# A change to a kernel

A Trainium2 kernel in Tile for eight cores. Each change is traced through the code before it is run; then its result is given, and at the end why.

## The inputs

From the reference program:

~~~python
kernel_name = 'mk_perceiver_d1_seqx_r4_47c91e'
~~~

The reference program's inputs, by name, type and shape, before any split over the cores:

~~~text
x: bfloat16 [64, 32, 512]
ctx_1024: bfloat16 [64, 257, 256]
L0_xattn_Wq: bfloat16 [512, 2048]
L0_xattn_Wk: bfloat16 [256, 2048]
L0_xattn_Wv: bfloat16 [256, 2048]
L0_xattn_Wo: bfloat16 [2048, 512]
L0_xattn_gq: bfloat16 [128]
L0_xattn_gk: bfloat16 [128]
L0_attn_key: bfloat16 [2, 512, 512]
L0_attn_value: bfloat16 [2, 512, 512]
L0_attn_Wqkv: bfloat16 [1536, 512]
L0_attn_Wproj: bfloat16 [512, 512]
L0_attn_bproj: bfloat16 [512]
L0_ffn_gate_w: bfloat16 [8, 512]
L0_ffn_gate_b: bfloat16 [8]
L0_ffn_bias: bfloat16 [8]
L0_ffn_w1: bfloat16 [8, 352, 512]
L0_ffn_b1: bfloat16 [8, 352]
L0_ffn_w2: bfloat16 [8, 512, 352]
L0_ffn_b2: bfloat16 [8, 512]
~~~

## The kernel

This version passes the check below.

~~~python
import concourse.bass as bass
from concourse import mybir
from concourse.masks import make_identity
from concourse.kernels.custom_comms.mesh import (
    tile_mesh_allgather_device,
    tile_mesh_alltoall_device,
)
F32 = mybir.dt.float32
BF = mybir.dt.bfloat16
I32 = mybir.dt.int32
AF = mybir.ActivationFunctionType
OP = mybir.AluOpType
AX = mybir.AxisListType
ET = mybir.EngineType
GROUPS = [list(range(8))]
BIG = 3.0e38
def input_shard_spec():
    return {}
def kernel(tc, ins, outs):
    nc = tc.nc
    P = 128
    NB, SQ, T, C, D, H = 8, 32, 257, 256, 512, 16
    EPS = 1e-5
    x, ctx = ins["x"], ins["ctx_1024"]
    out = outs[0]
    ORDERED = {ET.PE, ET.Activation, ET.DVE, ET.SP, ET.Pool}
    with (
        tc.sbuf_pool(name="const", bufs=1) as cpool,
        tc.sbuf_pool(name="wts", bufs=1) as wpool,
        tc.sbuf_pool(name="act", bufs=1) as apool,
        tc.sbuf_pool(name="work", bufs=2) as work,
        tc.sbuf_pool(name="small", bufs=5) as small,
        tc.psum_pool(name="psk", bufs=3) as psk,
        tc.psum_pool(name="psm", bufs=2) as psm,
        tc.manual_schedule(engines=ORDERED),
    ):
        wk = wpool.tile([P, 2, 2048], BF, name="wk", tag="s8")
        wq = wpool.tile([P, 4, 2048], BF, name="wq", tag="s1")
        qs = wpool.tile([P, H, 256], BF, name="qs", tag="s2b")
        sqq = wpool.tile([P, NB, H, SQ], BF, name="sqq", tag="s2c")
        wpp = wpool.tile([P, 2, 4, 512], BF, name="wpp", tag="s2a")
        wpn = apool.tile([P, 4, 512], BF, name="wpn", tag="oT")
        wp = wpool.tile([P, 2, 4, 4, P], BF, name="wp")
        ctxn = wpool.tile([P, NB, 2, C], BF, name="ctxn", tag="cn")
        ctx3 = wpool.tile([P, NB, C], BF, name="ctx3")
        wv = wpool.tile([P, 2, 2048], BF, name="wv")
        xs = apool.tile([P, 2, D], BF, name="xs")
        sm = cpool.tile([16, 896], BF, name="sm")
        smT = cpool.tile([P, 7, 16], BF, name="smT")
        gcol = cpool.tile([P, 2], BF, name="gcol")
        ident = cpool.tile([P, P], BF, name="ident")
        ones = cpool.tile([P, 32], BF, name="ones")
        bp = wpool.tile([P, D], BF, name="bp")
        b2p = wpool.tile([P, D], BF, name="b2p")
        gb = wpool.tile([P, 2, 8], BF, name="gb")
        gbs = wpool.tile([P, 8], F32, name="gbs")
        gqk = cpool.tile([P, 1], F32, name="gqk")
        def bases(eng):
            pid = eng.partition_id()
            par = pid // 4
            quad = pid % 4
            return [par * 16 + quad * 4, quad * 4 - par * 16 + 17]
        ctxf = ctx[:, :, :].rearrange("b t c -> (b t) c")
        ctxr = ctx[:, :, :].rearrange("(i r) t c -> r i t c", r=32)
        xf_ = x[:, :, :].rearrange("b q d -> (b q) d")
        def pos(b):
            t, p = b // 4, b % 4
            i = p // 2 if t == 0 else 1 - p // 2
            return t, p, i, p % 2
        OFF = [0] * 4 + [15] * 4
        ctxTt = {}
        def load_ctxT(b):
            t, p, i, cl = pos(b)
            ctxTt[b] = wpool.tile([P, 2, 272], BF, name="ctxT", bufs=4)
            r0 = (base[cl] + (32 * i + 2 * t)) * T - OFF[b]
            nc.sync.dma_start_transpose(out=ctxTt[b][:], in_=ctxf[bass.ds(r0, 272), :])
        def cT(b, cc):
            return ctxTt[b][:, cc, OFF[b] : OFF[b] + T]
        def load_xs(b, eng, bs):
            t, p, i, cl = pos(b)
            r0 = (bs[cl] + (32 * i + 2 * t)) * SQ
            eng.dma_start(out=xs[32 * p : 32 * p + 32, t, :], in_=xf_[bass.ds(r0, 32), :])
        def sidx(b):
            t, p, i, cl = pos(b)
            return 4 * t + 2 * i + cl
        def load_ctxn(t):
            for b in range(4 * t, 4 * t + 4):
                t, p, i, cl = pos(b)
                nc.sync.dma_start(
                    out=ctxn[:, b, :, :],
                    in_=ctxr[bass.ds(base[cl] + 2 * t, 1), i, 0:256, :].rearrange("o (k p) c -> p (o k) c", p=P),
                )
            for cl in range(2):
                nc.sync.dma_start(
                    out=ctx3[0:1, 4 * t : 4 * t + 4, :].rearrange("p (i l) c -> p l i c", l=2)[:, cl],
                    in_=ctxr[bass.ds(base[cl] + 2 * t, 1), :, 256, :],
                )
        wkv = ins["L0_xattn_Wk"][:, :].rearrange("(k p) n -> p k n", p=P)
        wqv = ins["L0_xattn_Wq"][:, :].rearrange("(k p) n -> p k n", p=P)
        def load_wk(eng, j):
            eng.dma_start(out=wk[:, :, 512 * j : 512 * j + 512], in_=wkv[:, :, 512 * j : 512 * j + 512])
        load_wk(nc.scalar, 0)
        nc.scalar.preload_act_table_set("natural_log_exp_and_others")
        base = bases(nc.sync)
        load_ctxT(0)
        for j in range(1, 4):
            load_wk(nc.sync, j)
        for b in range(2):
            load_xs(b, nc.sync, base)
        load_ctxT(1)
        make_identity(nc, ident[:])
        pbase = bases(nc.gpsimd)
        for b in (4, 5, 6, 7, 2, 3):
            load_xs(b, nc.gpsimd, pbase)
        nc.vector.memset(sm[:], 0.0)
        nc.vector.memset(ones[:], 1.0)
        eps_t = cpool.tile([P, 1], F32, name="eps")
        nc.vector.memset(eps_t[:], EPS)
        for i, nm_ in enumerate(("L0_xattn_gq", "L0_xattn_gk")):
            nc.scalar.dma_start(out=gcol[:, i : i + 1], in_=ins[nm_][:].unsqueeze(1))
        def LSM():
            nc.sync.dma_start(out=sm[0:8, 0:512], in_=ins["L0_ffn_gate_w"][:, :])
            nc.sync.dma_start(out=sm[0:8, 512:768], in_=ins["L0_ffn_b1"][:, 0:256])
            nc.sync.dma_start(out=sm[0:8, 768:896], in_=ins["L0_ffn_b1"][:, 224:352])
        def LSMT():
            nc.sync.dma_start_transpose(out=smT[:], in_=sm[:])
        for j in range(4):
            nc.sync.dma_start(out=wq[:, :, 512 * j : 512 * j + 512], in_=wqv[:, :, 512 * j : 512 * j + 512])
        load_ctxT(2)
        load_ctxT(3)
        nc.sync.dma_start(
            out=wpn[:], in_=ins["L0_attn_Wproj"][:, :].rearrange("(a p) n -> p a n", p=P)
        )
        NPB = 2
        pbuf = [apool.tile([P, 4, 384], BF, name=f"pbuf{i}") for i in range(NPB)]
        for i in range(NPB):
            nc.vector.memset(pbuf[i][:, :, 256:384], 0.0)
        nc.vector.memset(b2p[:], 0.0)
        nc.vector.memset(ctx3[:], 0.0)
        def MS():
            for t in range(2):
                nc.gpsimd.memset(a2i[t][:], 0.0)
            nc.gpsimd.memset(combp[:], 0.0)
        warm = psm.tile([P, P], F32, name="warm", tag="m")
        for _ in range(30):
            nc.tensor.matmul(warm[:], lhsT=ident[:], rhs=ident[:], start=True, stop=True)
        sqt, rkt, mnt, smt = {}, {}, {}, {}
        st = {}
        def rsqrt(v, eng):
            y = small.tile([P, 1], F32, name="nry")
            if eng == "act":
                nc.scalar.activation(out=y[:], in_=v, func=AF.Ln, bias=eps_t[:], scale=1.0)
                nc.scalar.activation(out=y[:], in_=y[:], func=AF.Exp, scale=-0.5)
                return y
            a = small.tile([P, 1], F32, name="nra")
            n = small.tile([P, 1], F32, name="nrn")
            t = small.tile([P, 1], F32, name="nrt")
            nc.vector.tensor_scalar(out=a[:], in0=v, scalar1=EPS, scalar2=None, op0=OP.add)
            nc.vector.tensor_scalar(
                out=t[:].bitcast(I32), in0=a[:].bitcast(I32), scalar1=1, scalar2=None,
                op0=OP.logical_shift_right,
            )
            nc.vector.tensor_scalar(out=n[:], in0=a[:], scalar1=-0.5, scalar2=None, op0=OP.mult)
            nc.vector.tensor_scalar(
                out=y[:].bitcast(I32), in0=t[:].bitcast(I32), scalar1=-1.0, scalar2=float(0x5F3759DF),
                op0=OP.mult, op1=OP.add,
            )
            for _ in range(2):
                nc.vector.scalar_tensor_tensor(
                    out=t[:], in0=y[:], scalar=n[:], in1=y[:], op0=OP.mult, op1=OP.mult
                )
                nc.vector.scalar_tensor_tensor(
                    out=y[:], in0=t[:], scalar=1.5, in1=y[:], op0=OP.add, op1=OP.mult
                )
            return y
        def transpose_half(dst, src, eng):
            tp = psm.tile([P, 4, P], BF, name="tp", tag="m")
            for k in range(4):
                nc.tensor.transpose(tp[:, k, :], src[:, k * P : (k + 1) * P], ident[:])
            if eng == "act":
                nc.scalar.copy(out=dst, in_=tp[:])
            else:
                nc.vector.tensor_copy(out=dst, in_=tp[:])
        kbt = {}
        def K(b, hp):
            if hp == 0:
                kbt[b] = apool.tile([P, H, T], BF, name=f"kb{b}", tag=f"kb{b % 3}")
            if hp % 2 == 0:
                sqt[b, hp // 2] = work.tile([P, 4, T], BF, name="sq", bufs=4)
            sq = sqt[b, hp // 2]
            kp = psk.tile([P, 2, 512], F32, name="kp", tag="k")
            for i in range(2):
                h = 2 * hp + i
                for cc in range(2):
                    nc.tensor.matmul(
                        kp[:, i, 0:T], lhsT=wk[:, cc, h * P : (h + 1) * P], rhs=cT(b, cc),
                        start=(cc == 0), stop=(cc == 1),
                    )
            kd = kbt[b][:, 2 * hp : 2 * hp + 2, :]
            if hp in ((0, 4) if b < 7 else (0, 3, 4)):
                nc.vector.tensor_copy(out=kd, in_=kp[:, :, 0:T])
            else:
                nc.scalar.copy(out=kd, in_=kp[:, :, 0:T])
            dst = sq[:, 2 * (hp % 2) : 2 * (hp % 2) + 2, :]
            eng = nc.gpsimd if hp % 2 == 0 and not (b == NB - 1 and hp == 6) else nc.vector
            eng.tensor_tensor(out=dst, in0=kd, in1=kd, op=OP.mult)
        def S(b, gp):
            ss = psk.tile([P, 2, 512], F32, name="ss", tag="k")
            for i in range(2):
                sq = sqt.pop((b, 2 * gp + i))
                for j in range(4):
                    nc.tensor.matmul(
                        ss[32 * j : 32 * j + 32, i, 0:T], lhsT=ones[:, 0:32], rhs=sq[:, j, :],
                        start=True, stop=True, tile_position=(0, 32 * j),
                    )
            rk = work.tile([P, 2, T], F32, name="rk", bufs=5)
            nc.scalar.activation(out=rk[:], in_=ss[:, :, 0:T], func=AF.Ln, bias=eps_t[:], scale=1.0 / 128.0)
            st["rk", b, gp] = rk
            for i in range(2):
                rkt[b, 2 * gp + i] = rk[:, i, :]
        def S2(b, gp):
            rk = st["rk", b, gp]
            nc.scalar.activation(out=rk[:], in_=rk[:], func=AF.Exp, scale=-0.5)
        def Cc(b, g):
            if b == NB - 1:
                if g % 2 == 0:
                    st["sp7"] = psk.tile([P, 2, 512], F32, name="sp7", tag="k")
                sp = st["sp7"][:, g % 2, :]
            else:
                sp = psm.tile([P, 512], F32, name="sp", tag="m")[:]
            for j in range(4):
                h = 4 * g + j
                nc.tensor.matmul(
                    sp[32 * j : 32 * j + 32, 0:T], lhsT=qs[:, h, b * SQ : (b + 1) * SQ], rhs=kbt[b][:, h, :],
                    start=True, stop=True, tile_position=(0, 32 * j),
                )
            if g == 0:
                mnt[b] = small.tile([P, 4], F32, name="mn", bufs=4)
                smt[b] = small.tile([P, 4], F32, name="sme", bufs=4)
            st["sp", b, g] = sp
            if b < NB - 1:
                Cr(b, g)
        def Cr(b, g):
            sp = st["sp", b, g]
            rk = rkt[b, g]
            nc.vector.tensor_tensor_reduce(
                out=rk, in0=sp[:, 0:T], in1=rk, scale=rq[:, b * 4 + g : b * 4 + g + 1], scalar=-BIG,
                op0=OP.mult, op1=OP.max, accum_out=mnt[b][:, g : g + 1],
            )
            if g % 2 == 1 or b == NB - 1:
                m2 = mnt[b][:, g - 1 : g + 1] if b < NB - 1 else mnt[b][:, g : g + 1]
                nc.vector.tensor_scalar(out=m2, in0=m2, scalar1=-1.0, scalar2=None, op0=OP.mult)
        def E(b, g):
            rk = rkt.pop((b, g))
            pb_ = pbuf[b % NPB]
            nc.scalar.activation(
                out=pb_[:, g, 0:T], in_=rk, func=AF.Exp, bias=mnt[b][:, g : g + 1], scale=1.0,
                accum_out=smt[b][:, g : g + 1],
            )
        def F(b, g2):
            pb_ = pbuf[b % NPB]
            s2 = smt[b][:, 2 * g2 : 2 * g2 + 2]
            nc.vector.reciprocal(out=s2, in_=s2)
            for g in (2 * g2, 2 * g2 + 1):
                nc.vector.tensor_scalar(
                    out=pb_[:, g, 0:258], in0=pb_[:, g, 0:258], scalar1=smt[b][:, g : g + 1], scalar2=None,
                    op0=OP.mult,
                )
        pTt, avTt = {}, {}
        def Tr(b, parts=(0, 1, 2, 3)):
            if b not in pTt:
                pTt[b] = work.tile([P, 12, P], BF, name="pT")
            lo, hi = parts[0], parts[-1] + 1
            nc.sync.dma_start_transpose(
                out=pTt[b][:, 3 * lo : 3 * hi, :], in_=pbuf[b % NPB][:, lo:hi, :].rearrange("p g t -> p (g t)")
            )
        def TrP(g2):
            if g2 == 0:
                pTt[7] = work.tile([P, 12, P], BF, name="pT")
                st["tpP"] = psk.tile([P, 16, P], BF, name="tpP", tag="k")
            tpP = st["tpP"]
            for i in range(6):
                g, c = 2 * g2 + i // 3, i % 3
                nc.tensor.transpose(
                    tpP[:, 8 * g2 + i, :], pbuf[7 % NPB][:, g, c * P : (c + 1) * P], ident[:]
                )
        def TrPe(g2):
            tpP = st["tpP"]
            cp = nc.vector.tensor_copy if g2 == 0 else nc.scalar.copy
            cp(out=pTt[7][:, 6 * g2 : 6 * g2 + 6, :], in_=tpP[:, 8 * g2 : 8 * g2 + 6, :])
        def V(b, cc):
            if b % 4 == 0 and cc == 0:
                avTt[b // 4] = apool.tile([P, 2, H, P], BF, name="avT")
            avT = avTt[b // 4]
            pTv = pTt[b][:].rearrange("p (g c) n -> p g c n", c=3)
            if b == NB - 1:
                if cc == 0:
                    st["avp"] = psk.tile([P, 2, 512], F32, name="avp7", tag="k")
                ap_ = st["avp"][:, cc, :]
            else:
                ap_ = psm.tile([P, 512], F32, name="avp", tag="m")[:]
            for ch in range(3):
                lw = ctxn[:, b, ch, cc * P : (cc + 1) * P] if ch < 2 else ctx3[:, sidx(b), cc * P : (cc + 1) * P]
                nc.tensor.matmul(
                    ap_.rearrange("p (g n) -> p g n", g=4), lhsT=lw, rhs=pTv[:, :, ch, :],
                    start=(ch == 0), stop=(ch == 2),
                )
            st["avq", b, cc] = ap_
            if b < 5:
                Ve(b, cc)
        def Ve(b, cc):
            avT, ap_ = avTt[b // 4], st["avq", b, cc]
            cp = nc.scalar.copy if b == NB - 1 and cc == 0 else nc.vector.tensor_copy
            cp(
                out=avT[:, cc, :, (b % 4) * SQ : (b % 4 + 1) * SQ],
                in_=ap_.rearrange("p (h q) -> p h q", h=H),
            )
        xT = work.tile([P, 4, 256], BF, name="xT", tag="t2", bufs=3)
        rq = apool.tile([P, 32], F32, name="rq")
        def LN1(t):
            st_ = small.tile([P, 6], F32, name="lnst")
            nc.vector.bn_stats(out=st_[:], in_=xs[:, t, :])
            mv = small.tile([P, 2], F32, name="lnmv")
            nc.vector.bn_aggr(out=mv[:], in_=st_[:])
            st["mv1", t] = mv
        def LN1b(t):
            mv = st["mv1", t]
            rs = rsqrt(mv[:, 1:2], "act")
            xn = work.tile([P, D], BF, name="xn", tag="t1", bufs=5)
            nc.vector.tensor_scalar(
                out=xn[:], in0=xs[:, t, :], scalar1=mv[:, 0:1], scalar2=rs[:], op0=OP.subtract, op1=OP.mult
            )
            st["ln1", t] = xn
        def LT1(t):
            transpose_half(xT[:, :, t * P : (t + 1) * P], st["ln1", t], "dve")
        def GQK():
            nc.vector.tensor_scalar(
                out=gqk[:], in0=gcol[:, 0:1], scalar1=float(128.0**-0.5), scalar2=None, op0=OP.mult
            )
            nc.vector.tensor_tensor(out=gqk[:], in0=gqk[:], in1=gcol[:, 1:2], op=OP.mult)
        def Q(hp):
            qp_ = psm.tile([P, 2, 256], F32, name="qps", tag="m")
            for i in range(2):
                h = 2 * hp + i
                for k in range(4):
                    nc.tensor.matmul(
                        qp_[:, i, :], lhsT=wq[:, k, h * P : (h + 1) * P], rhs=xT[:, k, :],
                        start=(k == 0), stop=(k == 3),
                    )
            nc.scalar.copy(out=qs[:, 2 * hp : 2 * hp + 2, :], in_=qp_[:])
            src = qs[:, 2 * hp : 2 * hp + 2, :].rearrange("p h (b q) -> p h b q", b=NB)
            nc.vector.tensor_tensor(
                out=sqq[:, :, 2 * hp : 2 * hp + 2, :].rearrange("p b h q -> p h b q"),
                in0=src, in1=src, op=OP.mult,
            )
            nc.vector.tensor_scalar(
                out=qs[:, 2 * hp : 2 * hp + 2, :], in0=qs[:, 2 * hp : 2 * hp + 2, :], scalar1=gqk[:],
                scalar2=None, op0=OP.mult,
            )
        def RQ():
            rqp = psm.tile([P, 32], F32, name="rqp", tag="m")
            for b in range(NB):
                for g in range(4):
                    nc.tensor.matmul(
                        rqp[:, b * 4 + g : b * 4 + g + 1], lhsT=sqq[:, b, 4 * g : 4 * g + 4, :],
                        rhs=ones[:, 0:1], start=True, stop=True,
                    )
            nc.scalar.activation(out=rq[:], in_=rqp[:], func=AF.Ln, bias=eps_t[:], scale=1.0 / 128.0)
            nc.scalar.activation(out=rq[:], in_=rq[:], func=AF.Exp, scale=-0.5)
        x1 = apool.tile([P, 2, D], F32, name="x1")
        x2 = apool.tile([P, 2, D], F32, name="x2")
        a2i = [apool.tile([P, 8, P], BF, name=f"a2i{t}") for t in range(2)]
        wts = {}
        def WV(hf, h4):
            if h4 == 0:
                st["oT", hf] = apool.tile([P, H, P], BF, name="oT")
            oT, avT = st["oT", hf], avTt[hf]
            op_ = psm.tile([P, 4, P], F32, name="op", tag="m")
            for i in range(4):
                h = 4 * h4 + i
                for cc in range(2):
                    nc.tensor.matmul(
                        op_[:, i, :], lhsT=wv[:, cc, h * P : (h + 1) * P], rhs=avT[:, cc, h, :],
                        start=(cc == 0), stop=(cc == 1),
                    )
            if hf == 0:
                nc.vector.tensor_copy(out=oT[:, 4 * h4 : 4 * h4 + 4, :], in_=op_[:])
            else:
                nc.scalar.copy(out=oT[:, 4 * h4 : 4 * h4 + 4, :], in_=op_[:])
        def WO(hf, h4):
            if h4 == 0:
                st["xo", hf] = psk.tile([P, 2, 512], F32, name="xo", tag="k")[:, 0, :]
            xo, wo = st["xo", hf], wts["wo"]
            for h in range(4 * h4, 4 * h4 + 4):
                nc.tensor.matmul(xo, lhsT=st["oT", hf][:, h, :], rhs=wo[:, h, :], start=(h == 0), stop=(h == 15))
        def X1(hf):
            nc.vector.tensor_tensor(out=x1[:, hf, :], in0=st["xo", hf], in1=xs[:, hf, :], op=OP.add)
        def X1s(hf):
            st_ = small.tile([P, 6], F32, name="lnst")
            nc.vector.bn_stats(out=st_[:], in_=x1[:, hf, :])
            mv = small.tile([P, 2], F32, name="lnmv")
            nc.vector.bn_aggr(out=mv[:], in_=st_[:])
            st["mv2", hf] = mv
        def X1b(hf):
            mv = st["mv2", hf]
            rs = rsqrt(mv[:, 1:2], "act")
            xn = work.tile([P, D], BF, name="xn", tag="t1", bufs=5)
            nc.vector.tensor_scalar(
                out=xn[:], in0=x1[:, hf, :], scalar1=mv[:, 0:1], scalar2=rs[:], op0=OP.subtract, op1=OP.mult
            )
            st["xn", hf] = xn
        def TR2(hf):
            xT2 = work.tile([P, 4, P], BF, name="xT2", tag="t1", bufs=5)
            transpose_half(xT2[:], st["xn", hf], "act")
            st["xT2", hf] = xT2
        def QK(hf, w):
            if w == 0:
                st["qkT", hf] = work.tile([P, 2, 4, P], BF, name="qkT", tag="t2", bufs=3)
            qkT, xT2 = st["qkT", hf], st["xT2", hf]
            if hf == 0:
                if w == 0:
                    st["qkp"] = psk.tile([P, 2, 4, P], F32, name="qkp", tag="k")
                qkp = st["qkp"][:, w]
            else:
                qkp = psm.tile([P, 4, P], F32, name="qkp", tag="m")[:]
            for g in range(4):
                for k in range(4):
                    nc.tensor.matmul(
                        qkp[:, g, :], lhsT=wts["wqkv"][:, g, w, k, :], rhs=xT2[:, k, :],
                        start=(k == 0), stop=(k == 3),
                    )
            st["qkp", hf, w] = qkp
            if hf == 1:
                QKe(hf, w)
        def QKe(hf, w):
            nc.scalar.copy(out=st["qkT", hf][:, w, :, :], in_=st["qkp", hf, w])
        def VV(hf):
            vp = psm.tile([P, 512], F32, name="vp", tag="m")
            for k in range(4):
                nc.tensor.matmul(
                    vp[:].rearrange("p (g n) -> p g n", g=4), lhsT=st["xT2", hf][:, k, :], rhs=wts["wqkv"][:, :, 2, k, :],
                    start=(k == 0), stop=(k == 3),
                )
            vs = work.tile([P, H, SQ], BF, name="vs", tag="t1", bufs=5)
            nc.scalar.copy(out=vs[:], in_=vp[:].rearrange("p (h n) -> p h n", h=H))
            st["vs", hf] = vs
        def SA(hf, i2):
            qkT = st["qkT", hf]
            if i2 == 0:
                st["e", hf] = work.tile([P, 4, 4, 32], F32, name="e", tag="t2", bufs=3)
            e = st["e", hf]
            sa = psk.tile([P, 2, 512], F32, name="sa", tag="k")
            for g in range(4):
                for ii in range(2):
                    i = 2 * i2 + ii
                    for b4 in range(4):
                        nc.tensor.matmul(
                            sa[32 * b4 : 32 * b4 + 32, ii, 32 * g : 32 * g + 32],
                            lhsT=qkT[32 * i : 32 * i + 32, 0, g, 32 * b4 : 32 * b4 + 32],
                            rhs=qkT[32 * i : 32 * i + 32, 1, g, 32 * b4 : 32 * b4 + 32],
                            start=True, stop=True, tile_position=(32 * i, 32 * b4),
                        )
            sav = sa[:, :, 0:128].rearrange("p i (g k) -> p i g k", g=4)
            amx = small.tile([P, 2, 4], F32, name="amx")
            nc.vector.tensor_reduce(out=amx[:], in_=sav, axis=AX.X, op=OP.max)
            nc.vector.tensor_tensor(
                out=e[:, 2 * i2 : 2 * i2 + 2, :, :], in0=sav,
                in1=amx[:].unsqueeze(3).to_broadcast([P, 2, 4, 32]), op=OP.subtract,
            )
        def SM(hf):
            e = st["e", hf]
            pa = work.tile([P, 4, 4, 32], F32, name="pa", tag="t2", bufs=3)
            asm = small.tile([P, 16], F32, name="asm")
            pan = work.tile([P, 16, 32], BF, name="pan", tag="t1", bufs=5)
            paT = work.tile([P, 16, 32], BF, name="paT", tag="t1", bufs=5)
            for i2 in range(2):
                sl = slice(2 * i2, 2 * i2 + 2)
                nc.scalar.activation(out=pa[:, sl], in_=e[:, sl], func=AF.Exp, scale=float(32.0**-0.5))
            if hf == 1:
                nc.scalar.preload_act_table_set("silu_and_others")
            st["pa", hf], st["asm", hf], st["pan", hf], st["paT", hf] = pa, asm, pan, paT
        def SMn(hf):
            pa, asm, pan, paT = st["pa", hf], st["asm", hf], st["pan", hf], st["paT", hf]
            for i2 in range(2):
                sl = slice(8 * i2, 8 * i2 + 8)
                pv = pa[:].rearrange("p i g k -> p (i g) k")[:, sl, :]
                nc.vector.tensor_reduce(out=asm[:, sl], in_=pv, axis=AX.X, op=OP.add)
                nc.vector.reciprocal(out=asm[:, sl], in_=asm[:, sl])
                nc.vector.tensor_tensor(
                    out=pan[:, sl, :], in0=pv, in1=asm[:, sl].unsqueeze(2).to_broadcast([P, 8, 32]), op=OP.mult
                )
                nc.vector.transpose(
                    out=paT[:, sl, :].rearrange("p a q -> p (a q)"),
                    in_=pan[:, sl, :].rearrange("p a q -> p (a q)"),
                )
        def AV(hf):
            ca = psk.tile([P, 2, 512], F32, name="ca", tag="k")
            for h in sorted(range(H), key=lambda h: h % 4):
                for p in range(4):
                    t_, p_, i, cl = pos(4 * hf + p)
                    pt = 2 * cl + i
                    hc = h ^ 2 if hf == 1 else h
                    nc.tensor.matmul(
                        ca[32 * pt : 32 * pt + 32, 0, 32 * hc : 32 * hc + 32],
                        lhsT=st["vs", hf][32 * p : 32 * p + 32, h, :],
                        rhs=st["paT", hf][32 * p : 32 * p + 32, (h % 4) * 4 + h // 4, :],
                        start=True, stop=True, tile_position=(32 * p, 32 * pt),
                    )
            for cl in range(2):
                for k1 in range(2):
                    src = ca[64 * cl : 64 * cl + 64, 0, :].rearrange("p (m k c q) -> p m k c q", m=4, k=2, c=2)[
                        :, :, :, k1, :
                    ]
                    dst = a2i[hf][64 * cl : 64 * cl + 64, :, :].rearrange(
                        "p (s m) (k c q) -> p m s k c q", s=2, k=2, c=2
                    )[:, :, cl ^ k1, :, k1, :]
                    if k1 == 0 or hf == 0:
                        nc.vector.tensor_copy(out=dst, in_=src)
                    else:
                        nc.scalar.copy(out=dst, in_=src)
        w1f = ins["L0_ffn_w1"][:, :, :].rearrange("e h d -> (e h) d")
        w2f = ins["L0_ffn_w2"][:, :, :].rearrange("e d h -> (e d) h")
        wov = ins["L0_xattn_Wo"][:, :].rearrange("(k p) n -> p k n", p=P)
        def LW1(s):
            tg = {2: "kb2", 3: "kb0"}.get(s, f"w1T{s}")
            t = (apool if s > 1 else wpool).tile([P, 4, 704], BF, name=f"w1T{s}", tag=tg)
            wts["w1", s] = t
            nc.sync.dma_start_transpose(out=t[:], in_=w1f[704 * s : 704 * s + 704, :])
        def LW2(c, s):
            if s == 0:
                wts["w2", c] = wpool.tile([P, 4096], BF, name=f"w2T{c}", tag=("s2a", "s2c", "s8")[c])
            c0 = (0, 128, 224)[c]
            t = wts["w2", c]
            nc.sync.dma_start_transpose(
                out=t[:, 2048 * s : 2048 * s + 2048].unsqueeze(1), in_=w2f[2048 * s : 2048 * s + 2048, c0 : c0 + P]
            )
        def LWO(k):
            if k == 0:
                wts["wo"] = wpool.tile([P, H, D], BF, name="wo", tag="s1")
            nc.sync.dma_start(out=wts["wo"][:, 4 * k : 4 * k + 4, :], in_=wov[:, 4 * k : 4 * k + 4, :])
        def LQKV():
            wqn = wpool.tile([P, 12, 512], BF, name="wqn", tag="s1")
            src = ins["L0_attn_Wqkv"][:, :].rearrange("(g hh c n) d -> hh c n g d", g=4, hh=4, c=3)
            dst = wqn[:].rearrange("p (g c) d -> p c g d", g=4)
            for hh in range(4):
                for c in range(3):
                    nc.sync.dma_start(out=dst[32 * hh : 32 * hh + 32, c, :, :], in_=src[hh, c])
            wts["wqn"] = wqn
        def LQKV2():
            wqkv = wpool.tile([P, 4, 3, 4, P], BF, name="wqkv")
            for i in range(2):
                nc.sync.dma_start_transpose(
                    out=wqkv[:, 2 * i : 2 * i + 2].rearrange("p g c k n -> p (g c k) n"),
                    in_=wts["wqn"][:, 6 * i : 6 * i + 6, :].rearrange("p a d -> p (a d)"),
                )
            wts["wqkv"] = wqkv
        def LWP(s_, a):
            if True:
                if True:
                    for cl in range(2):
                        xx = (cl + s_) % 2
                        nc.gpsimd.tensor_copy(
                            out=wpp[:, s_, a, :].rearrange("p (m c i n) -> p c m i n", m=4, c=2, i=2)[:, cl],
                            in_=wpn[:, a, :].rearrange("p (i x m n) -> p x m i n", i=2, x=2, m=4)[:, xx],
                        )
        def LWP2():
            for s_ in range(2):
                nc.sync.dma_start_transpose(
                    out=wp[:, s_].rearrange("p a m n -> p (a m) n"),
                    in_=wpp[:, s_].rearrange("p a n -> p (a n)"),
                )
        def LB():
            nc.sync.dma_start(out=bp[:], in_=ins["L0_attn_bproj"][:].partition_broadcast(P))
            nc.sync.dma_start(out=b2p[0:8, :], in_=ins["L0_ffn_b2"][:, :])
            nc.sync.dma_start(out=gb[:, 0, :], in_=ins["L0_ffn_gate_b"][:].partition_broadcast(P))
            nc.sync.dma_start(out=gb[:, 1, :], in_=ins["L0_ffn_bias"][:].partition_broadcast(P))
        def GB():
            nc.vector.tensor_tensor(out=gbs[:], in0=gb[:, 0, :], in1=gb[:, 1, :], op=OP.add)
        def LWV():
            nc.sync.dma_start(out=wv[:], in_=ins["L0_xattn_Wv"][:, :].rearrange("(k p) n -> p k n", p=P))
        b1f = cpool.tile([P, 3, 8], F32, name="b1f")
        def B1():
            nc.vector.tensor_copy(out=b1f[:], in_=smT[:, 4:7, 0:8])
        def BP(hf):
            nc.gpsimd.tensor_tensor(
                out=x2[64:128, 1 - hf, :], in0=x1[64:128, hf, :], in1=bp[64:128, :], op=OP.add
            )
            nc.gpsimd.tensor_tensor(out=x2[0:64, hf, :], in0=x1[0:64, hf, :], in1=bp[0:64, :], op=OP.add)
        guard = cpool.tile([P, 1], BF, name="guard")
        def A2A(o):
            if o == 0:
                for src in (pTt[6][:, 0, 0:1], wts["w1", 3][:, 0, 0:1], wts["w2", 2][:, 4095:4096]):
                    nc.gpsimd.tensor_copy(out=guard[:], in_=src)
            if o == 0:
                lt = apool.tile([P, 4096], BF, name="late0", tag="kb1")
            else:
                lt = wpool.tile([P, 4096], BF, name="late1", tag="s2b")
            st["a2o", o] = lt[:, 0:1024].rearrange("p (r t) -> p r t", r=8)
            st["cb", o] = lt[:, 1024:2048].rearrange("p (e t) -> p e t", e=8)
            st["fin", o] = lt[:, 2048:2560]
            st["xT3", o] = lt[:, 2560:3072].rearrange("p (k t) -> p k t", k=4)
            st["xL3", o] = lt[:, 3072:3584].rearrange("p (k t) -> p k t", k=4)
            tile_mesh_alltoall_device(tc, st["a2o", o], a2i[o][:], replica_groups=GROUPS)
        combp = apool.tile([P, 2, P], BF, name="combp")
        combT = apool.tile([P, 2, P], BF, name="combT")
        def PJ(o):
            xo = psm.tile([P, 512], F32, name="xp", tag="m")
            for r in range(8):
                nc.tensor.matmul(
                    xo[:].rearrange("p (a n) -> p a n", a=4), lhsT=st["a2o", o][:, r, :],
                    rhs=wp[:, r // 4, :, r % 4, :], start=(r == 0), stop=(r == 7),
                )
            st["xp", o] = xo
        def X2(o):
            nc.vector.tensor_tensor(out=x2[:, o, :], in0=st["xp", o][:], in1=x2[:, o, :], op=OP.add)
        def LN3(o):
            src = x2[:, o, :]
            st_ = small.tile([P, 6], F32, name="lnst")
            nc.vector.bn_stats(out=st_[:], in_=src)
            mv = small.tile([P, 2], F32, name="lnmv")
            nc.vector.bn_aggr(out=mv[:], in_=st_[:])
            rs = rsqrt(mv[:, 1:2], "act" if o == 0 else "dve")
            nm = small.tile([P, 1], F32, name="lnnm")
            nc.vector.tensor_scalar(
                out=nm[:], in0=mv[:, 0:1], scalar1=rs[:], scalar2=-1.0, op0=OP.mult, op1=OP.mult
            )
            st["ln3", o] = (mv, rs, nm)
        def LN3b(o):
            src = x2[:, o, :]
            mv, rs, nm = st["ln3", o]
            xh = work.tile([P, D], BF, name="xh", tag="t1", bufs=5)
            nc.scalar.activation(out=xh[:], in_=src, func=AF.Identity, bias=nm[:], scale=rs[:])
            xf = work.tile([P, D], F32, name="xf", tag="t2", bufs=3)
            nc.vector.tensor_scalar(
                out=xf[:], in0=src, scalar1=mv[:, 0:1], scalar2=rs[:], op0=OP.subtract, op1=OP.mult
            )
            st["xh", o], st["xf", o] = xh, xf
        def XL3(o):
            xl = work.tile([P, D], BF, name="xl", tag="t1", bufs=5)
            nc.vector.tensor_tensor(out=xl[:], in0=st["xf", o][:], in1=st["xh", o][:], op=OP.subtract)
            st["xl", o] = xl
        def TR3(o):
            transpose_half(st["xT3", o], st["xh", o], "act")
        def TR3b(o):
            transpose_half(st["xL3", o], st["xl", o], "dve")
        def GT(o):
            gp = psm.tile([P, 8], F32, name="gp", tag="m")
            for k in range(8):
                src = st["xT3", o] if k < 4 else st["xL3", o]
                nc.tensor.matmul(
                    gp[:], lhsT=src[:, k % 4, :], rhs=smT[:, k % 4, 0:8], start=(k == 0), stop=(k == 7)
                )
            gs = small.tile([P, 8], F32, name="gs")
            nc.vector.tensor_tensor(out=gs[:], in0=gp[:], in1=gbs[:], op=OP.add)
            m8 = small.tile([P, 8], F32, name="m8")
            nc.vector.max(out=m8[:], in_=gs[:])
            nm1 = small.tile([P, 1], F32, name="nm1")
            ge = small.tile([P, 8], F32, name="ge")
            nc.vector.tensor_scalar(
                out=nm1[:], in0=m8[:, 0:1], scalar1=m8[:, 1:2], scalar2=-0.5, op0=OP.add, op1=OP.mult
            )
            msk = small.tile([P, 8], F32, name="msk")
            nc.vector.tensor_scalar(
                out=msk[:], in0=gs[:], scalar1=m8[:, 1:2], scalar2=0.5, op0=OP.is_ge, op1=OP.mult
            )
            st["ge", o], st["msk", o], st["gs", o], st["nm1", o] = ge, msk, gs, nm1
        def GTt(o):
            nc.scalar.activation(
                out=st["ge", o][:], in_=st["gs", o][:], func=AF.Tanh, bias=st["nm1", o][:], scale=1.0
            )
        def GT2(o):
            nc.vector.scalar_tensor_tensor(
                out=combp[:, o, 0:8], in0=st["ge", o][:], scalar=1.0, in1=st["msk", o][:],
                op0=OP.add, op1=OP.mult,
            )
        def CB(o):
            ct = psm.tile([P, P], BF, name="ct", tag="m")
            nc.tensor.transpose(ct[:], combp[:, o, :], ident[:])
            nc.scalar.copy(out=combT[:, o, :], in_=ct[:])
            for e4 in range(2):
                cbp = psm.tile([P, 4, P], F32, name="cbp", tag="m")
                for i in range(4):
                    ee = 4 * e4 + i
                    nc.tensor.matmul(
                        cbp[:, i, :], lhsT=combp[:, o, ee : ee + 1].to_broadcast([P, P]), rhs=ident[:],
                        start=True, stop=True,
                    )
                dst = st["cb", o][:, 4 * e4 : 4 * e4 + 4, :]
                if e4 == 0:
                    nc.vector.tensor_copy(out=dst, in_=cbp[:])
                else:
                    nc.scalar.copy(out=dst, in_=cbp[:])
        hms = []
        hsl = []
        def FB(o):
            st["yy", o] = psk.tile([P, 2, 512], F32, name=f"y{o}", tag="k")
            st["y", o] = st["yy", o][:, 0, :]
            cs = slice(0, D) if o == 0 else slice(0, D // 2)
            nc.tensor.matmul(st["y", o][:, cs], lhsT=combT[:, o, :], rhs=b2p[:, cs], start=True, stop=False)
        def FZ(o, ee, eng="dve"):
            zp = psk.tile([P, 3, P], F32, name="zp", tag="k")
            if ee == 0:
                st["hma", o] = wpool.tile([P, 8, 3, P], BF, name=f"hma{o}", tag=("s1", "cn")[o])
            hs = st["hma", o][:, ee]
            for hc, off in enumerate((0, 128, 224)):
                c0_ = (ee % 2) * 352 + off
                for k in range(4):
                    nc.tensor.matmul(
                        zp[:, hc, :], lhsT=wts["w1", ee // 2][:, k, c0_ : c0_ + P], rhs=st["xT3", o][:, k, :],
                        start=(k == 0), stop=(k == 3),
                    )
            for hc in range(3):
                nc.scalar.activation(
                    out=hs[:, hc, :], in_=zp[:, hc, :], func=AF.Silu, bias=b1f[:, hc, ee : ee + 1], scale=1.0
                )
            hsl.append((o, hs, ee, eng))
        def FM():
            o, hs, ee, eng = hsl.pop(0)
            (nc.vector if eng == "dve" else nc.gpsimd).tensor_tensor(
                out=hs, in0=hs, in1=st["cb", o][:, ee, :].unsqueeze(1).to_broadcast([P, 3, P]), op=OP.mult
            )
            hms.append((o, hs, ee))
        def FYc(o, hm, ee, cs):
            for hc in range(3):
                kk = 96 if hc == 1 else P
                nc.tensor.matmul(
                    st["y", o][:, cs], lhsT=hm[0:kk, hc, :],
                    rhs=wts["w2", hc][0:kk, ee * D + cs.start : ee * D + cs.stop],
                    start=False, stop=(ee == 7 and hc == 2),
                )
        def FY():
            o, hm, ee = hms.pop(0)
            FYc(o, hm, ee, slice(0, D) if o == 0 else slice(0, D // 2))
        def FF(o, n, eng="dve"):
            FZ(o, n, eng)
            FM()
            if len(hms) > 1:
                FY()
        def FL():
            while hms:
                FY()
        def FL2():
            cs = slice(D // 2, D)
            st["y", 1] = st["yy", 1][:, 1, :]
            nc.tensor.matmul(st["y", 1][:, cs], lhsT=combT[:, 1, :], rhs=b2p[:, cs], start=True, stop=False)
            for ee in range(8):
                FYc(1, st["hma", 1][:, ee], ee, slice(D // 2, D))
        def FE(o, c0_=0, c1_=D):
            nc.vector.tensor_tensor(
                out=st["fin", o][:, c0_:c1_], in0=st["y", o][:, c0_:c1_], in1=x2[:, o, c0_:c1_], op=OP.add
            )
        outw = out[:, :, :].rearrange("(jm e) q d -> e q jm d", e=4)
        outv = out[:, :, :].rearrange("(j m e) q d -> j e q m d", j=4, e=4)
        def OUT(o, c0_=0, c1_=D):
            w = c1_ - c0_
            if o == 0:
                every = apool.tile([P, 8, w], BF, name="every0", tag="avT")
            else:
                every = wpool.tile([P, 8, w], BF, name=f"every1_{c0_}", tag="s1" if c0_ == 0 else "wv")
            tile_mesh_allgather_device(
                tc, every[:], st["fin", o][:, c0_:c1_], "R p f -> S p R f", replica_groups=GROUPS
            )
            ev_ = every[:].rearrange("p (s m) d -> p s m d", s=2)
            n = 0
            for k2 in range(2):
                e = 2 * k2 if o == 0 else 2 * (1 - k2)
                eng = nc.sync if k2 == 0 or o == 0 else nc.scalar
                eng.dma_start(
                    out=outw[e][:, 8 * o : 8 * o + 8, c0_:c1_], in_=every[64 * k2 : 64 * k2 + 32, :, :]
                )
            for s_ in range(2):
                for k2 in range(2):
                    for k1 in (1,):
                        j = (k1 + s_) % 2 + 2 * o
                        e = (2 * k2 if o == 0 else 2 * (1 - k2)) + k1
                        blk = 32 * (2 * k2 + k1)
                        eng = nc.sync if (n % 2 == 0 or o == 0) else nc.scalar
                        eng.dma_start(out=outv[j, e][:, :, c0_:c1_], in_=ev_[blk : blk + 32, s_, :, :])
                        n += 1
        ev = {}
        def at(t, fn, *a):
            ev.setdefault(t, []).append((fn, a))
        kb = [8 * b for b in range(NB)]
        QB = 9
        c0 = QB + 10
        cslot = []
        for b in range(NB):
            for g2 in range(2):
                t = kb[b] + ((10, 14) if b < 5 else (9, 12) if b == 5 else (8, 11.5))[g2]
                lo = c0 if not cslot else cslot[-1] + 2
                cslot.append(max(t, lo))
        tr = [cslot[2 * b + 1] + 4 for b in range(NB)]
        at(0.5, LN1, 1)
        at(2.5, LN1b, 1)
        at(2.05, LN1, 0)
        at(3.6, LN1b, 0)
        at(5.1, LT1, 1)
        at(6.2, LT1, 0)
        at(12, MS)
        at(8.6, GQK)
        at(10, LSM)
        at(17.6, LSMT)
        at(24, B1)
        at(0, load_ctxn, 0)
        at(0, LWV)
        at(0, load_ctxn, 1)
        at(0, LW1, 0)
        at(0, LW1, 1)
        for i in range(8):
            at(9.5 + i, LWP, i // 4, i % 4)
        at(10, load_ctxT, 4)
        at(28.3, LQKV)
        at(34.5, LQKV2)
        at(36, LB)
        at(17, load_ctxT, 5)
        at(17.5, LWP2)
        at(26, load_ctxT, 6)
        at(34, load_ctxT, 7)
        at(52, GB)
        for b in range(NB):
            for hp in range(8):
                at(kb[b] + hp, K, b, hp)
        for hp in range(8):
            at(QB + hp, Q, hp)
        at(QB + 9, RQ)
        for b in range(NB):
            for g2, so in enumerate((6, 10 if b < 5 else 9 if b < 7 else 8)):
                at(kb[b] + so + (1.3 if b + g2 == 0 else 0), S, b, g2)
                at(kb[b] + so + (2 if b + g2 == 0 else 1 if b < 7 or g2 == 0 else 0.4), S2, b, g2)
            for g in range(4):
                cs = cslot[2 * b + g // 2]
                if b == NB - 1:
                    at(64.1 if g < 2 else 64.5, Cc, b, g)
                    at(64.55, Cr, b, g)
                    at(64.6 if g < 2 else 64.72, E, b, g)
                    if g % 2 == 1:
                        at((64.7, 64.73)[g // 2], F, b, g // 2)
                        at((64.75, 64.752)[g // 2], TrP, g // 2)
                    continue
                at(cs + 0.01, Cc, b, g)
                at(cs + (2 + g % 2 if b < 6 else 1.2 + 0.6 * (g % 2)), E, b, g)
                if g % 2 == 1:
                    at(cs + (3.5 if b < 6 else 2.2), F, b, g // 2)
            if b < NB - 1:
                at(tr[b], Tr, b)
        tr[6], tr[7] = 61.8, 66
        vt = [tr[b] + 6 for b in range(NB)]
        vt[0], vt[1], vt[3], vt[4], vt[5] = 32, 36, 47.3, 55.2, 62.1
        vt[6], vt[7] = 64.59, 67
        for b in range(NB):
            at(vt[b], V, b, 0)
            at(vt[b] + (1 if b < 4 else 0.005), V, b, 1)
        for k in range(4):
            at(42.3, LWO, k)
        at(tr[4] + 0.3, LW2, 0, 0)
        at(tr[4] + 0.3, LW2, 0, 1)
        at(53, LW1, 2)
        at(tr[5] + 0.3, LW2, 1, 0)
        at(tr[5] + 0.3, LW2, 1, 1)
        at(60.2, LW1, 3)
        at(65.9, LW2, 2, 0)
        at(65.9, LW2, 2, 1)
        for h4 in range(4):
            at((50.3, 53.3, 53.6, 54.3)[h4], WV, 0, h4)
            at((52.5, 54.4, 55.1, 55.8)[h4], WO, 0, h4)
        at(56.8, X1, 0)
        at(60.4, X1s, 0)
        at(60.5, BP, 0)
        at(62, X1b, 0)
        at(64.58, TR2, 0)
        at(64.753, TrPe, 0)
        at(64.753, TrPe, 1)
        at(64.756, QKe, 0, 0)
        at(64.756, QKe, 0, 1)
        at(63.5, Ve, 5, 0)
        at(63.5, Ve, 5, 1)
        at(67.006, Ve, 7, 0)
        at(67.007, Ve, 7, 1)
        at(64.6, QK, 0, 0)
        at(64.754, QK, 0, 1)
        at(64.9, Ve, 6, 0)
        at(64.9, Ve, 6, 1)
        at(67.02, VV, 0)
        at(67.1, SA, 0, 0)
        at(67.1, SA, 0, 1)
        at(68.3, SM, 0)
        at(68.3, SMn, 0)
        h1 = 68
        for h4 in range(4):
            at(h1 + h4, WV, 1, h4)
            at(h1 + h4 + 1.5, WO, 1, h4)
        at(h1 + 2.7, AV, 0)
        at(h1 + 3.3, A2A, 0)
        FMn = lambda n: [(FM,)] * n
        FYn = lambda n: [(FY,)] * n
        seq = [
            (X1, 1), (X1s, 1), (BP, 1), (PJ, 0), (X1b, 1), (X2, 0), (TR2, 1), (LN3, 0), (QK, 1, 0), (QK, 1, 1), (LN3b, 0), (VV, 1),
            (XL3, 0), (SA, 1, 0), (SA, 1, 1), (TR3, 0), (SM, 1), (TR3b, 0), (FZ, 0, 0), (SMn, 1), (FZ, 0, 1), (GT, 0),
            (FZ, 0, 2), (FZ, 0, 3), (GTt, 0), (AV, 1), (A2A, 1), (GT2, 0), (FZ, 0, 4), (FZ, 0, 5), (CB, 0), *FMn(3),
            (FZ, 0, 6), *FMn(3), (PJ, 1), (FZ, 0, 7), (X2, 1), (FB, 0), *FYn(3), (LN3, 1), *FYn(1), (LN3b, 1),
            *FYn(1), (TR3, 1), (XL3, 1), *FMn(2), *FYn(1), (TR3b, 1), (FZ, 1, 0), (GT, 1), (GTt, 1), (FZ, 1, 1), (GT2, 1), *FYn(1),
            (CB, 1), (FZ, 1, 2), *FMn(3), *FYn(1), (FE, 0), (OUT, 0), (FZ, 1, 3), (FB, 1), *FMn(1), (FZ, 1, 4), *FYn(2),
            *FMn(1), (FZ, 1, 5), *FYn(1), *FMn(1), (FZ, 1, 6), *FYn(1), *FMn(1), (FZ, 1, 7), *FYn(1), *FMn(1), *FYn(3),
            (FE, 1, 0, D // 2), (FL2,), (OUT, 1, 0, D // 2), (FE, 1, D // 2, D), (OUT, 1, D // 2, D),
        ]
        for n, (fn, *a) in enumerate(seq):
            at(h1 + 5.5 + 0.01 * n, fn, *a)
        for t in sorted(ev):
            for fn, a in ev[t]:
                fn(*a)
~~~

## The check

Each version is built for the chip and then run in the instruction-level simulator with its race detector on. The run must end, and the outputs must be finite and agree with the reference within bounds. A version can fail by a data race, a semaphore race, a deadlock, NaN or inf, wrong values, a read of memory that it has not written, or a refusal by the build. The simulator fills memory that was never written with NaN and refuses most reads of bytes that still belong to an earlier tile. Tile gives a tile its slot at its first write; tiles of one tag take their slots in the order in which the code first writes them, while other ready work may be reordered; a deadlock over slots is found when the kernel is built.

## Change 1, to the kernel above

~~~diff
--- before.py
+++ after.py
@@ -30,6 +30,7 @@
         tc.sbuf_pool(name="act", bufs=1) as apool,
         tc.sbuf_pool(name="work", bufs=2) as work,
         tc.sbuf_pool(name="small", bufs=5) as small,
+        tc.tile_pool(name="dram", bufs=2, space=bass.MemoryType.DRAM) as dpool,
         tc.psum_pool(name="psk", bufs=3) as psk,
         tc.psum_pool(name="psm", bufs=2) as psm,
         tc.manual_schedule(engines=ORDERED),
@@ -42,7 +43,8 @@
         wpn = apool.tile([P, 4, 512], BF, name="wpn", tag="oT")
         wp = wpool.tile([P, 2, 4, 4, P], BF, name="wp")
         ctxn = wpool.tile([P, NB, 2, C], BF, name="ctxn", tag="cn")
-        ctx3 = wpool.tile([P, NB, C], BF, name="ctx3")
+        ctx3 = wpool.tile([P, C], BF, name="ctx3")
+        c256 = cpool.tile([P, NB, 2], F32, name="c256")
         wv = wpool.tile([P, 2, 2048], BF, name="wv")
         xs = apool.tile([P, 2, D], BF, name="xs")
         sm = cpool.tile([16, 896], BF, name="sm")
@@ -80,9 +82,6 @@
             t, p, i, cl = pos(b)
             r0 = (bs[cl] + (32 * i + 2 * t)) * SQ
             eng.dma_start(out=xs[32 * p : 32 * p + 32, t, :], in_=xf_[bass.ds(r0, 32), :])
-        def sidx(b):
-            t, p, i, cl = pos(b)
-            return 4 * t + 2 * i + cl
         def load_ctxn(t):
             for b in range(4 * t, 4 * t + 4):
                 t, p, i, cl = pos(b)
@@ -90,11 +89,8 @@
                     out=ctxn[:, b, :, :],
                     in_=ctxr[bass.ds(base[cl] + 2 * t, 1), i, 0:256, :].rearrange("o (k p) c -> p (o k) c", p=P),
                 )
-            for cl in range(2):
-                nc.sync.dma_start(
-                    out=ctx3[0:1, 4 * t : 4 * t + 4, :].rearrange("p (i l) c -> p l i c", l=2)[:, cl],
-                    in_=ctxr[bass.ds(base[cl] + 2 * t, 1), :, 256, :],
-                )
+            if t == 1:
+                nc.sync.dma_start(out=ctx3[0:1, :], in_=ctxr[bass.ds(base[1] + 2, 1), 0, 256, :])
         wkv = ins["L0_xattn_Wk"][:, :].rearrange("(k p) n -> p k n", p=P)
         wqv = ins["L0_xattn_Wq"][:, :].rearrange("(k p) n -> p k n", p=P)
         def load_wk(eng, j):
@@ -299,21 +295,41 @@
                 ap_ = st["avp"][:, cc, :]
             else:
                 ap_ = psm.tile([P, 512], F32, name="avp", tag="m")[:]
-            for ch in range(3):
-                lw = ctxn[:, b, ch, cc * P : (cc + 1) * P] if ch < 2 else ctx3[:, sidx(b), cc * P : (cc + 1) * P]
+            nch = 3 if b == NB - 1 else 2
+            for ch in range(nch):
+                lw = ctxn[:, b, ch, cc * P : (cc + 1) * P] if ch < 2 else ctx3[:, cc * P : (cc + 1) * P]
                 nc.tensor.matmul(
                     ap_.rearrange("p (g n) -> p g n", g=4), lhsT=lw, rhs=pTv[:, :, ch, :],
-                    start=(ch == 0), stop=(ch == 2),
+                    start=(ch == 0), stop=(ch == nch - 1),
                 )
             st["avq", b, cc] = ap_
             if b < 5:
                 Ve(b, cc)
         def Ve(b, cc):
             avT, ap_ = avTt[b // 4], st["avq", b, cc]
-            cp = nc.scalar.copy if b == NB - 1 and cc == 0 else nc.vector.tensor_copy
-            cp(
-                out=avT[:, cc, :, (b % 4) * SQ : (b % 4 + 1) * SQ],
-                in_=ap_.rearrange("p (h q) -> p h q", h=H),
+            dst = avT[:, cc, :, (b % 4) * SQ : (b % 4 + 1) * SQ]
+            src = ap_.rearrange("p (h q) -> p h q", h=H)
+            if b < NB - 1:
+                nc.vector.scalar_tensor_tensor(
+                    out=dst, in0=pbc[b][:].rearrange("p g (j q) -> p (g j) q", q=SQ), scalar=c256[:, b, cc : cc + 1],
+                    in1=src, op0=OP.mult, op1=OP.add,
+                )
+            elif cc == 0:
+                nc.scalar.copy(out=dst, in_=src)
+            else:
+                nc.vector.tensor_copy(out=dst, in_=src)
+        pbc = {}
+        def C256(b):
+            nc.gpsimd.tensor_copy(out=c256[:, b, :], in_=ctxTt[b][:, :, OFF[b] + 256])
+        def PB(b):
+            pbc[b] = work.tile([P, 4, P], BF, name="pbc")
+            row = pTt[b][0:1].rearrange("p (g c) n -> p g c n", c=3)[:, :, 2, :]
+            dr = dpool.tile([1, 512], BF, name="plast")
+            nc.sync.dma_start(out=dr[:].rearrange("o (g n) -> o g n", g=4), in_=row)
+            st["plast", b] = dr
+        def PB2(b):
+            nc.sync.dma_start(
+                out=pbc[b][:].rearrange("p g n -> p (g n)"), in_=st["plast", b][0, :].partition_broadcast(P)
             )
         xT = work.tile([P, 4, 256], BF, name="xT", tag="t2", bufs=3)
         rq = apool.tile([P, 32], F32, name="rq")
@@ -786,7 +802,7 @@
         cslot = []
         for b in range(NB):
             for g2 in range(2):
-                t = kb[b] + ((10, 14) if b < 5 else (9, 12) if b == 5 else (8, 11.5))[g2]
+                t = kb[b] + ((10, 14) if b < 5 else (9, 12) if b == 5 else (8, 10.9))[g2]
                 lo = c0 if not cslot else cslot[-1] + 2
                 cslot.append(max(t, lo))
         tr = [cslot[2 * b + 1] + 4 for b in range(NB)]
@@ -794,13 +810,13 @@
         at(2.5, LN1b, 1)
         at(2.05, LN1, 0)
         at(3.6, LN1b, 0)
-        at(5.1, LT1, 1)
-        at(6.2, LT1, 0)
+        at(8.2, LT1, 1)
+        at(8.5, LT1, 0)
         at(12, MS)
         at(8.6, GQK)
         at(10, LSM)
         at(17.6, LSMT)
-        at(24, B1)
+        at(40, B1)
         at(0, load_ctxn, 0)
         at(0, LWV)
         at(0, load_ctxn, 1)
@@ -847,6 +863,10 @@
         vt = [tr[b] + 6 for b in range(NB)]
         vt[0], vt[1], vt[3], vt[4], vt[5] = 32, 36, 47.3, 55.2, 62.1
         vt[6], vt[7] = 64.59, 67
+        for b in range(NB - 1):
+            at(tr[b] + 2.6, PB, b)
+            at(tr[b] + 4.8, PB2, b)
+            at(kb[b] + 1.5, C256, b)
         for b in range(NB):
             at(vt[b], V, b, 0)
             at(vt[b] + (1 if b < 4 else 0.005), V, b, 1)
~~~

### Trace

1. Hunks in order.
 - A DRAM pool `dpool` with `bufs=2` is opened.
 - `ctx3` shrinks from `[P, NB, C]` to `[P, C]`, and `c256` `[P, NB, 2]` F32 is new in `cpool`.
 - `sidx` is removed.
 - `load_ctxn` loads one token row, only at `t == 1`.
 - `V` runs two chunks for `b < 7` and three for `b == 7`. `Ve` becomes `scalar_tensor_tensor` for `b < 7`, reading `pbc[b]`, `c256` and PSUM.
 - `C256`, `PB` and `PB2` are new, with tags `pbc` (`work`, two slots) and `plast` (`dpool`, `bufs=2`).
 - `cslot` of the second half of batches 6 and 7 moves from 11.5 to 10.9.
 - `LT1` moves to 8.2 and 8.5, and `B1` to 40.
 - A loop places `PB` at `tr[b] + 2.6`, `PB2` at `tr[b] + 4.8` and `C256` at `kb[b] + 1.5`.

2. Space. `ctx3` falls from 8·256·2 = 4096 bytes to 512. `pbc` adds 2·4·128·2 = 2048 and `c256` adds 8·2·4 = 64 before padding. The net is a decrease of about 1.4 KiB, so SBUF space closes. No PSUM tile is added.

3. Is the remaining `ctx3` row the right one? `pos(7)` gives t = 1, p = 3, i = 1 − 1 = 0, cl = 1. The load reads `ctxr[bass.ds(base[1] + 2, 1), 0, 256, :]`, which is `base[cl] + 2 * t` with i = 0 and token 256, shape `[1, 256]`. The destination `ctx3[0:1, :]` has the same shape. `nc.vector.memset(ctx3[:], 0.0)` is traced before the time-0 loads, so rows 1 to 127 hold zero. `V(7)` reads `ctx3[:, cc * P : (cc + 1) * P]`, which is in range. With `sidx` gone, no other line names it. This closes.

4. Does `C256` read loaded bytes? `ctxTt[b][:, :, OFF[b] + 256]` is column 256 or 271 of 272, shape `[P, 2]`, and the output `c256[:, b, :]` is `[P, 2]`. Both lie in SBUF, so GpSimd may touch them. `load_ctxT(4)` is at 10 and `C256(4)` at 33.5; `load_ctxT(5)` is at 17 against 41.5; `load_ctxT(6)` at 26 against 49.5. Slot reuse: `load_ctxT(4)` takes the slot of batch 0, whose readers `K(0, 7)` at 7 and `C256(0)` at 1.5 are earlier; likewise batch 1 ends at 15 before the load at 17. This closes.

5. Is the new arithmetic right? `pTt[b][0:1]` viewed as `p (g c) n`, chunk 2, is token 256 for all g and n, where n = 32·j + q. `pbc` viewed as `p (g j) q` gives head 4g + j and query q, `[P, 16, 32]`, which matches `src` as `p h q` and `dst`. The scalar `c256[:, b, cc : cc + 1]` is context channel cc·128 + p, the same partition as the output of `V`. The formula `pbc * c256 + src` restores the missing chunk. It has one tensor input in PSUM, which fits the Trainium skill's PSUM page, where a VectorE instruction may take at most one; all operands start at partition 0. This closes as legal and correct in value, provided `pbc[b]` has been filled.

6. DRAM hop. `PB` writes `dr` and `PB2` reads it, both on `nc.sync`. The Trainium skill's DMA page says that two DMAs on one queue are not ordered and that the second must wait on the first's semaphore. `dr` is a pool tile, so Tile records the read after write and puts the wait there. Tag `plast`: batch 2 writes after `PB2(0)`. This closes.

7. When do the calls run? `cslot` starts with c0 = 9 + 10 = 19.
 - b0: 19, 21. b1: 23, 25. b2: 27, 30. b3: 34, 38.
 - b4: 42, 46. b5: 49, 52. b6: 56, 58.9. b7: 64, 66.9.
 - `tr` = 25, 29, 34, 42, 50, 56, 62.9, 70.9.
 `Tr(b)` is placed with these values, so `Tr(6)` stands at 62.9. After that, `tr[6], tr[7] = 61.8, 66` overwrites two entries, and the added loop comes later, so it uses 61.8 for batch 6.

8. Is `pbc[b]` written before `Ve(b, 0)` reads it? `PB2` against the first `Ve`:
 - b0: 29.8 against 32.
 - b1: 33.8 against 36.
 - b2: 38.8 against tr + 6 = 40.
 - b3: 46.8 against 47.3.
 - b4: 54.8 against 55.2.
 - b5: 60.8 against 63.5, from `at(63.5, Ve, 5, 0)`.
 - b6: 61.8 + 4.8 = 66.6 against 64.9, from `at(64.9, Ve, 6, 0)`.
 Batch 6 is the wrong way round. `PB(6)` at 64.4 only makes the tile object `pbc[6]` and writes the DRAM row, so the dictionary lookup in `Ve(6)` succeeds. The only write of `pbc[6]` is `PB2(6)`, and it is traced 1.7 units after both `Ve(6, 0)` and `Ve(6, 1)`.

9. Can anything repair that order? `for t in sorted(ev)` calls the functions by time, so the vector read of `pbc[6]` is recorded first. Dependencies follow trace order; the later DMA becomes a write after the read, and no read-after-write edge exists. VectorE is in `ORDERED`, so program order holds there. A tile receives its slot at its first write, so at the read `pbc[6]` has no written bytes of its own: whatever slot it had would hold `pbc[4]` data or nothing. Even with `Tr(6)` used instead of 61.8, `PB2` would fall later still. The suspicion therefore does not close.

10. Remaining places. Slots of `pbc` for other batches: `PB2(2)` at 38.8 needs `Ve(0, 1)` at 33; `PB2(5)` at 60.8 needs `Ve(3, 1)` at 48.3. No cycle arises there. `pT` slots: `Tr(2)` at 34 follows `PB(0)` at 27.6 and `V(0, 1)` at 33; `TrP(0)` at 64.75 follows `PB(5)` at 58.6 and `V(5)` at 62.1.

11. The moved calls. `LT1` at 8.2 and 8.5 fills `xT` before `Q` at 9, and its inputs come from `LN1b` at 2.5 and 3.6. `B1` at 40 follows `LSMT` at 17.6 and precedes `FZ` after 73. For batch 6, `Cc` at 58.91 follows `S2(6, 1)` at 58; `E` at 60.1 and 60.7 precedes `F` at 61.1 and `Tr(6)` at 62.9. All close.

12. Weighing. The certain fault on every schedule is the read of `pbc[6]` by `Ve(6, 0)` before any write exists. The forecast is a read of never-written memory, or of another tile's bytes. A build-time stop over the slotless tile, as a refusal or a slot deadlock, is the lesser possibility. Everything else closed.

Verdict before the run: it reads memory that it has not written, or goes out of bounds (chance of passing: 4 in 100).

### Result

The version read memory that it had not written, or went out of bounds.

~~~text
concourse.bass_interp.WorkerFailure: Worker process crashed during simulation: 1 (exit code 1), 2 (exit code 1), 3 (exit code 1), 4 (exit code 1), 5 (exit code 1), 6 (exit code 1), 7 (exit code 1), 8 (exit code 1)
Worker 1 raised RuntimeError: Attempt to read data for sbuf tensor pbc_1596 (id: 158) accessed memory that's potentially conflicting with
- pbc_1322 (line 325, id: 132)
(The other workers' errors are in this exception's `raised`, and on stderr.)
~~~

## Trying a fix

Step 8 found this fault: `pbc_1596` is likely `pbc[6]`, read by `Ve(6, 0)` at 64.9; `pbc_1322`, to which line 325 belongs, is likely `pbc[4]`. Only batch 6 needs its `PB2` moved, between `PB(6)` at 64.4 and that read.

~~~diff
--- before.py
+++ after.py
@@ -866,5 +866,5 @@
         for b in range(NB - 1):
             at(tr[b] + 2.6, PB, b)
-            at(tr[b] + 4.8, PB2, b)
+            at(tr[b] + 4.8 if b < 6 else 64.5, PB2, b)
             at(kb[b] + 1.5, C256, b)
         for b in range(NB):
~~~

`Tr(6)` at 62.9, `PB(6)` at 64.4, `PB2(6)` at 64.5 and `Ve(6)` at 64.9 now stand in data order, so the read waits for the fill. Reusing the slot of `pbc[4]` waits only for `Ve(4, 1)` at 55.205, hence no cycle. No tile or byte is added. The remaining risk is a later fault hidden by the crash, such as rounding or a race at the DRAM hop; both look unlikely. Chance of passing: 87 in 100.

The patched version passed the check.

The run confirms that placing `PB2(6)` at 64.5 removes the refusal and that outputs agree with the reference; the patched version was not run on a chip. Since the patch moves only the write of batch 6, the pass bears out that `pbc_1596` is `pbc[6]`; that `pbc_1322` is `pbc[4]` remains an inference from the two slots of the tag. The patch cures the fault: the fill is recorded before the multiply. It keeps all of the change and only moves `PB2(6)` ahead in the order. The printed times show no other batch to mend.

## Why change 1 failed

The rule comes from the code and the stated checker rule: calls are traced in `for t in sorted(ev)`, dependencies follow that order, and most reads of bytes that still belong to an earlier tile are refused, as this one by `Ve(6, 0)` was. Before the change `Ve` read only PSUM, which `V` had filled earlier in the trace, and the last token came through `ctx3`.

A chip would be harmed: by the code, `Ve(6)` would multiply `c256` by old bytes, so batch 6 would lose its correct last-token term.

The trace in hindsight. The forecast was right. Step 8 decided it, with the overwrite of `tr[6]` noted in step 7. The message settles step 9's open choice of slot contents: another `pbc` tile's bytes were met, not empty memory. It sets aside step 12's lesser possibility of a build-time stop. The trace named no second fault, and none showed; the patched version keeps the `scalar_tensor_tensor`, the DRAM hop and the moved `LT1` and `B1` calls that the other steps closed.

To carry over. When a change adds a producer placed by a table of times, compare its write with every consumer's time for each batch, using for each call the table's value in force where that call is placed (62.9 for `Tr(6)`, 61.8 as the base for `PB2(6)`); creating the tile object earlier does not count as a write.
